# A change to a kernel

A Trainium2 kernel in raw Bass. Each change is traced through the code before it is run; then its result is given, and at the end why.

## The inputs

The reference program's inputs, by name, type and shape:

~~~text
x: float32 [64, 64, 256]
ctx_512: float32 [64, 64, 64]
L0_attn_Wq: float32 [256, 2048]
L0_attn_Wk: float32 [256, 2048]
L0_attn_Wv: float32 [256, 4096]
L0_attn_Wo: float32 [4096, 256]
L0_attn_Wa: float32 [256, 16]
L0_attn_Wb: float32 [256, 16]
L0_attn_qcw: float32 [2048, 4]
L0_attn_qcb: float32 [2048]
L0_attn_kcw: float32 [2048, 4]
L0_attn_kcb: float32 [2048]
L0_attn_vcw: float32 [4096, 4]
L0_attn_vcb: float32 [4096]
L0_ffn_w1: float32 [1024, 256]
L0_ffn_b1: float32 [1024]
L0_ffn_w2: float32 [256, 1024]
L0_ffn_b2: float32 [256]
~~~

## The kernel

This version passes the check below. Parts that the changes do not touch are left out, as marked.

~~~python
from contextlib import ExitStack
import numpy as np
import concourse.bass as bass
from concourse import mybir
ALU = mybir.AluOpType
ACT = mybir.ActivationFunctionType
F32 = mybir.dt.float32
F16 = mybir.dt.float16
AX_X = mybir.AxisListType.X
ds = bass.ds
P = 128
T = 64
E = 256
NB = 64
GT = 512
G = NB * T // GT
NP = GT // P
NH = 16
DK = 128
CD = 64
F = 1024
FB = F // P
WS = 64.0
D8 = 8
BL = 32
# ... lines 26 to 32 left out
C_ID, C_LE, C_UTC, C_MQ = 0, 128, 256, 320
# ... lines 34 to 50 left out
def build(nc, x, ctxT, ctxR, wall, wo, wab, cw, w1, b1, w2, b2, cst, out):
    ctx = ExitStack()
    with ctx:
        def sb(name, shape, dt=F32):
            return ctx.enter_context(nc.sbuf_tensor(name, shape, dt))
        def sem(name):
            return ctx.enter_context(nc.semaphore(name))
        WH = sb("WH", [P, 2, NH * 512], F16)
        WL = sb("WL", [P, 2, NH * 512], F16)
        WO = sb("WO", [P, 2 * NH, E])
        SCR = sb("SCR", [P, 8192])
        CST = sb("CST", [P, NCST])
        CW = sb("CW", [P, NH, 20])
# ... lines 64 to 66 left out
        W1 = sb("W1", [P, 2, F], F16)
        W2 = sb("W2", [P, FB, E], F16)
        B1 = sb("B1", [P, FB])
        B2 = sb("B2", [P, E])
        XP = sb("XP", [P, 2, NP, E])
        XN = sb("XN", [P, 2, NP, E])
        XB = sb("XB", [P, 2, 4, GT + 1], F16)
        XV = sb("XV", [P, 4, GT], F16)
        XK = sb("XK", [P, 4, GT], F16)
        STT6 = sb("STT6", [P, 2, NP, 6])
        MV = sb("MV", [P, 2, NP, 2])
        RSTD = sb("RSTD", [P, 2, NP])
        VE = sb("VE", [P, 2, NP])
        MHALF = sb("MHALF", [P, BL])
# ... lines 81 to 83 left out
        KQ = sb("KQ", [P, 2, 2, GT])
        SQ = sb("SQ", [P, GT])
        NEG = sb("NEG", [P, NP, BL])
        U0S = sb("U0S", [P, NP, T])
        M = sb("M", [P, 2, NP, T])
        KN = sb("KN", [P, 2, BL])
# ... lines 90 to 95 left out
        ONES = sb("ONES", [P, BL])
        VB = sb("VB", [P, 64, 2, 9])
        MX = sb("MX", [P, 2, 8])
# ... lines 99 to 104 left out
        BED = dram("BED", [P, G * 64])
# ... lines 106 to 109 left out
        QND = dram("QND", [NBAT, P, BL])
        X1D = dram("X1D", [G, P, NP, E])
        def scr(lo, n):
            return SCR[:, lo:lo + n]
        V = XN[:, 0].rearrange("p a e -> p (a e)").rearrange("p (b t) -> p b t", t=GT)
        VW = XN[:, 1]
# ... lines 116 to 122 left out
        RHQ = [V.rearrange("p a (h t) -> p (a h) t", t=T), VW.rearrange("p a (h t) -> p (a h) t", t=T)]
# ... lines 124 to 133 left out
        PGV = [scr(4096 + 512 * i, 512).rearrange("p (a k t) -> p a k t", a=NP, k=2) for i in range(2)]
        PGVF = [scr(4096 + 512 * i, 512) for i in range(2)]
        EN = [scr(5120 + 512 * i, 512).rearrange("p (l t) -> p l t", t=T) for i in range(2)]
        T1 = [scr(6144 + 512 * i, 512).rearrange("p (l t) -> p l t", t=T) for i in range(2)]
        EQM = [scr(7168 + 256 * i, 256) for i in range(2)]
        QS = [scr(7680 + 128 * i, 128) for i in range(2)]
        WHF, WLF = [w[:, :, :].rearrange("p c n -> p (c n)").bitcast(F32) for w in (WH, WL)]
        WOF = WO[:, :, :].rearrange("p n e -> p (n e)")
# ... lines 142 to 150 stand in the diff
        QT = [KQ[:, n] for n in range(2)]
        RS = U0S[:, 0, 0:32]
        OB = M[:, 0].rearrange("p a t -> p (a t)").rearrange("p (n d) -> p n d", d=D8)
        ident = CST[:, C_ID:C_ID + 128]
        BANK = [ctx.enter_context(nc.psum_tensor(f"PS{i}", [P, GT], F32)) for i in range(8)]
        PJ = BANK[0:4]
        CH, VWB = BANK[4], BANK[5]
        AC = BANK[6:8]
        psN = CH[:, 0:128].rearrange("p (a t) -> p a t", a=NP)
# ... lines 160 to 166 stand in the diff
                       ld_kn0 ld_kn1 st_pg0 st_pg1 st_qs0 st_qs1 ld_lp ld_bl ld_ql st_le ld_xa st_x1 ld_y0 ld_y1 ld_y2 ld_kg0 ld_kg1 ld_vt0 ld_vt1 st_out0 st_out1 st_out2""",
            "pool": "rstd masked sq lane kg_zero vb_done rstd_a rstd_b hh_done b2_done",
            "act": """xh_done gate_s dec_exp tap0 tap1 tap2 tap3 silu0 silu1 silu2 silu3 vw_ev n_ev qs_ev qt_done xh2 exp_done pt_done gelu_done""",
            "dve": """ln_step xl_done z_done gate_v rhq_done conv0 conv1 conv2 conv3 m_done pg_done xa_done
                      ln_a ln_b xl2 mx_done sub_done rs_done ob_done nrm_done hl_done x3_done zero_e""",
            "pe": """tr_done gate_mm dec_mm proj0 proj1 proj2 proj3 vw_mm nu_mm qs_mm h_mm out_mm gr_mm
                     tr_a tr_b sc_mm pt_mm pv_mm f1_mm f2_mm""",
        }
        names += " ".join(owned.values()).split()
        S = {n: sem(n) for n in names}
# ... lines 177 to 180 left out
        def at(count):
            return count + 1
# ... lines 183 to 185 left out
        def pairs(h, per=1, more=0):
# ... lines 187 to 216 left out
        def _(sp):
# ... lines 218 to 271 left out
            def load_values(w):
# ... lines 273 to 283 left out
                if off % 2 == 0:
# ... lines 285 to 295 left out
                    for n in range(2):
                        src = QND[b].rearrange("o p i -> (o p i)").rearrange("(l n t) -> n l t", n=2, t=T)[n, l0:l0 + 8, :]
# ... lines 298 to 331 left out
            def load_beta(k):
# ... lines 333 to 336 left out
                for q in range(4):
                    src = BED[32 * q:32 * q + 32].rearrange("i (b l) -> b i l", l=BL)[ds(g * 2 + off // 8, 1)]
# ... lines 339 to 352 left out
            def keep(g):
                sp.wait_ge(S["xa_done"], at(g * 2 + 2))
                sp.nop(nofuse=True)
                sp.dma_start(X1D[ds(g, 1)].rearrange("o p n e -> (o p) n e"), XP[:, 0]).then_inc(S["st_x1"], 16)
# ... lines 357 to 361 left out
            def step(v, k):
# ... lines 363 to 368 left out
                if exists(v):
# ... lines 370 to 374 left out
                    if v[1] % NH == 1 and after(v, NH):
                        keep(v[0] + (v[1] // NH - 1))
# ... lines 377 to 389 left out
                if ph == 0 and exists(back(k, 16)):
                    store_lanes(back(k, 16))
                if ph == 0 and exists(back(k, 8)):
                    load_beta(back(k, 8))
# ... lines 394 to 401 stand in the diff
                    sp.wait_ge(S["kg_zero"], at(i + 1))
                else:
                    sp.wait_ge(S["sc_mm"], at(8 * (i - 1)))
                for c in range(2):
                    for r in range(4):
                        for q in range(4):
                            row = 32 * r + D8 * q
                            kv = 4 * c + r
                            sp.dma_start(KG[s][row:row + D8, c, :, q, :],
                                         ctxT[i, D8 * kv:D8 * kv + D8, :].rearrange("d (b t) -> d b t", t=T)).then_inc(S[f"ld_kg{s}"], 16)
            def attended(i):
                s = i % 2
                if i >= 2:
                    sp.wait_ge(S["vb_done"], at(2 * i - 2))
                for n in range(2):
                    sp.dma_start(VTS[s][64 * n:64 * n + 64], ctxR[i]).then_inc(S[f"ld_vt{s}"], 16)
            def rows(i):
                s = i % 3
                sp.wait_ge(S[f"st_out{s}"], at(16 * (i // 3)))
                sp.dma_start(XC[s], X1D[i]).then_inc(S[f"ld_y{s}"], 16)
            def result(i):
# ... lines 423 to 431 stand in the diff
            rows(2)
            for i in range(G):
                if i + 2 < G:
                    keys(i + 2)
                    attended(i + 2)
                result(i)
                if i + 3 < G:
                    rows(i + 3)
# ... lines 440 to 442 left out
        def _(pool):
            start_counts(pool, "pool")
            nc.gpsimd.memset(MHALF[:, :], -0.5).then_inc(S["zeroed"], 1)
# ... lines 446 to 449 left out
            for g in range(G):
                pool.wait_ge(S["ln_step"], at(g * 13 + 9))
                nc.gpsimd.tensor_tensor(RSTD[:, 0], VE[:, 0], MHALF[:, 0:NP], ALU.pow).then_inc(S["rstd"], 1)
            pool.wait_ge(S["tern_sum"], 2)
            nc.gpsimd.partition_all_reduce(SMALL[:, 2:4], SMALL[:, 0:2], P, bass.bass_isa.ReduceOp.add).then_inc(S["tern_all"], 1)
            for g in range(G):
                for p in range(NP):
                    for n in range(2):
                        pool.wait_ge(S["dec_exp"], at(8 * g + 2 * p + n + 1))
                        eq = EQB[g % 2][:, 8 * n:8 * n + 8, p, :]
                        nc.gpsimd.tensor_tensor(eq, eq, CST[:, C_MQ:C_MQ + 64][:, None, :].broadcast_to([P, 8, T]), ALU.mult).then_inc(S["masked"], 1)
            def lanes_begin(k):
                def done(n):
# ... lines 463 to 534 left out
            def value_blocks(i):
                pool.wait_ge(S[f"ld_vt{i % 2}"], at(32 * (i // 2) + 32))
                if i >= 2:
                    pool.wait_ge(S["pv_mm"], at(4 * i - 4))
                for n in range(2):
                    pool.wait_ge(S["vb_done"], at(2 * i + n))
# ... lines 541 to 570 stand in the diff
            A_ = nc.scalar
            def split(n):
                act.wait_ge(LW[n % 4], 16 * (n // 4 + 1))
                A_.activation(WH[:, n // 4, (n % 4) * 2048:(n % 4 + 1) * 2048], SCR[:, (n % 4) * 2048:(n % 4 + 1) * 2048],
                              ACT.Copy, scale=WS).then_inc(S["w_hi"], 1)
            for g in range(G):
# ... lines 577 to 580 left out
                for c in range(2):
                    act.wait_ge(S["tr_done"], at(2 * g + c + 1))
                    A_.activation(XB[:, s, c, 0:GT], PJ[2 * s + c][:, :], ACT.Copy).then_inc(S["xh_done"], 1)
# ... lines 584 to 586 left out
            A_.activation(GEX[:, 0], LTA, ACT.Exp, scale=-1.0).then_inc(S["gate_s"], 1)
            A_.activation(GEX[:, 1], ZG[:, :, 16:32], ACT.Exp, scale=-1.0).then_inc(S["gate_s"], 1)
            act.wait_ge(S["gate_v"], at(3))
            A_.activation(LTA, GEX[:, 0], ACT.Ln).then_inc(S["gate_s"], 1)
            for g in range(G):
# ... lines 592 to 595 left out
                for p in range(NP):
                    for n in range(2):
                        act.wait_ge(S["dec_mm"], at(8 * g + 2 * p + n + 1))
                        A_.activation(EQB[g % 2][:, 8 * n:8 * n + 8, p, :], PJ[2 * (p % 2) + n][:, :].rearrange("p (h t) -> p h t", h=8),
                                      ACT.Exp).then_inc(S["dec_exp"], 1)
            def tap(h, b):
# ... lines 602 to 604 left out
                A_.activation(Y[:, b, :], PJ[b][:, :], ACT.Identity, scale=CW[:, h[1] % NH, cw0 + 3:cw0 + 4],
                              bias=CW[:, h[1] % NH, cw0 + 4:cw0 + 5]).then_inc(S[f"tap{b}"], 1)
# ... lines 607 to 616 left out
            def values(w, half):
# ... lines 618 to 622 left out
                for i in range(2):
                    a = 2 * half + i
                    l = 4 * (off % 8) + a
                    ins = A_.activation(VW[:, a, :], VWB[:, E * i:E * i + E], ACT.Copy, scale=KN[:, kn, l:l + 1])
                ins.then_inc(S["vw_ev"], 1)
            def inverse_parts(v):
# ... lines 629 to 631 left out
                A_.activation(U0S[:, :, :], psU, ACT.Copy).then_inc(S["n_ev"], 1)
            def query_sums(k):
                s = k[1] % 2
                act.wait_ge(S["qs_mm"], heads(k, 1, 1))
                act.wait_ge(S[f"st_qs{s}"], pairs(k, 16))
                A_.activation(QS[s], psQ, ACT.Copy).then_inc(S["qs_ev"], 1)
# ... lines 638 to 662 left out
            schedule(act, step)
            def queries(i):
                for c in range(2):
                    act.wait_ge(S["tr_a"], at(2 * i + c + 1))
# ... lines 667 to 677 stand in the diff
                    act.wait_ge(S["sub_done"], at(n + 1))
                    A_.activation(ES[n % 8], ES[n % 8], ACT.Exp, scale=float(D8) ** -0.5).then_inc(S["exp_done"], 1)
            def transposed(i, u):
                for j in range(2):
                    n = 16 * i + 2 * u + j
# ... lines 683 to 706 stand in the diff
            V_ = nc.vector
            dve.wait_ge(S["ld_const"], 80)
            V_.tensor_copy(ABH[:, :, :], AB32[:, :, :]).then_inc(S["conv_scaled"], 1)
            cwv = CW[:, :, :].rearrange("p h (b n) -> p (h b) n", n=5)[:, :, 0:4]
            V_.tensor_scalar(cwv, cwv, 1.0 / WS, None, ALU.mult).then_inc(S["conv_scaled"], 1)
            dve.wait_ge(S["conv_scaled"], 2)
            V_.tensor_tensor(ABL[:, :, :], AB32[:, :, :], ABH[:, :, :], ALU.subtract).then_inc(S["conv_scaled"], 1)
            V_.memset(XB[:, :, :, GT:GT + 1], 0.0).then_inc(S["conv_scaled"], 1)
            def pair_stats(done, n0, src):
                dve.wait_ge(S[done], at(n0))
                for p in range(NP):
                    V_.bn_stats(STT6[:, 0, p, :], src[:, p, :]).then_inc(S[done], 1)
            def norm_stats(done, n0):
                dve.wait_ge(S[done], at(n0 + 4))
                dve.nop(nofuse=True)
                for p in range(NP):
                    V_.bn_aggr(MV[:, 0, p, :], STT6[:, 0, p, :]).then_inc(S[done], 1)
                dve.wait_ge(S[done], at(n0 + 8))
                V_.tensor_scalar(VE[:, 0], MV[:, 0, :, 1], 1e-5, None, ALU.add).then_inc(S[done], 1)
            def norm_apply(done, src, dst):
                for p in range(NP):
                    V_.tensor_scalar(dst[:, p, :], src[:, p, :], MV[:, 0, p, 0:1], RSTD[:, 0, p:p + 1], ALU.subtract, ALU.mult).then_inc(S[done], 1)
            def low_parts(g):
                s = g % 2
                for c in range(2):
                    dve.wait_ge(S["xh_done"], at(2 * g + c + 1))
                    V_.tensor_tensor(XB[:, s, 2 + c, 0:GT], PJ[2 * s + c][:, :], XB[:, s, c, 0:GT], ALU.subtract).then_inc(S["xl_done"], 1)
            def gates_in(g):
                dve.wait_ge(S["gate_mm"], at(g + 1))
                V_.tensor_copy(ZG[:, NP * g:NP * g + NP, :], BANK[4 + g % 2][:, 0:128].rearrange("p (a n) -> p a n", a=NP)).then_inc(S["z_done"], 1)
# ... lines 737 to 802 left out
            def conv(h, b, m):
# ... lines 804 to 808 left out
                pv = PJ[b][:, :].rearrange("p (n t) -> p n t", t=T)
# ... lines 810 to 812 left out
            def state_product(v):
# ... lines 814 to 818 left out
                V_.tensor_tensor(M[:, v[1] % 2], psU, T1[u][:, l0:l0 + 4, :], ALU.mult).then_inc(S["m_done"], 1)
            def decayed_grams(k):
                s = k[1] % 2
                dve.wait_ge(S["gr_mm"], heads(k, 1, 1))
                dve.wait_ge(S[f"ld_eq{s}"], pairs(k, 16, 16))
                dve.wait_ge(S[f"st_pg{s}"], pairs(k, 16))
                V_.tensor_tensor(PGK[s].rearrange("p (a k t) -> p a k t", a=NP, k=2), gram,
                                 EQM[s].rearrange("p (a t) -> p a t", a=NP)[:, :, None, :].broadcast_to([P, NP, 2, T]), ALU.mult).then_inc(S["pg_done"], 1)
            def residual(g):
                dve.wait_ge(S["out_mm"], at(g * NH + NH))
                dve.wait_ge(S["ld_xa"], at(g * 16 + 16))
                for n in range(2):
                    xv = XP[:, 0, 2 * n:2 * n + 2, :].rearrange("p a e -> p (a e)")
                    V_.tensor_tensor(xv, AC[n][:, :], xv, ALU.add).then_inc(S["xa_done"], 1)
            def step(v, k):
# ... lines 834 to 845 left out
                if exists(back(k)):
                    decayed_grams(back(k))
                if exists(k):
                    for m in (1, 2, 3):
# ... lines 850 to 886 stand in the diff
                dve.wait_ge(S["rs_done"], at(n + 1))
                dve.wait_ge(S["nrm_done"], at(n))
                V_.tensor_tensor(OB[:, :, :], pv[:, :, 0:8], RS[:, :][:, :, None].broadcast_to([P, 32, D8]), ALU.mult).then_inc(S["ob_done"], 1)
# ... lines 890 to 943 stand in the diff
            mm = nc.tensor.matmul
            pe.wait_ge(S["ld_const"], 80)
            pe.wait_ge(S["conv_scaled"], 4)
            def transposes(g):
# ... lines 948 to 951 left out
                for c in range(2):
                    for p in range(NP):
                        ins = nc.tensor.transpose(PJ[2 * s + c][:, P * p:P * p + P], XN[:, s, p, P * c:P * c + P], ident)
                    ins.then_inc(S["tr_done"], 1)
            def gates(g):
# ... lines 957 to 960 left out
                for p in range(NP):
                    for n in range(2):
                        k = 0
                        for c in range(2):
                            for xi, wt in ((c, ABH), (2 + c, ABH), (c, ABL)):
                                o = P * p + 1 - n
                                ins = mm(BANK[4 + s][:, 32 * p + 16 * n:32 * p + 16 * n + 16], XB[:, s, xi, o:o + P], wt[:, c, 16 * n:16 * n + 16],
                                         start=(k == 0), stop=(k == 5))
                                k += 1
                ins.then_inc(S["gate_mm"], 1)
# ... lines 971 to 988 left out
            def project(h, b, xb, loaded):
# ... lines 990 to 993 left out
                for c in range(2):
                    for wt, xi in ((WH, c), (WH, 2 + c), (WL, c)):
                        ins = mm(PJ[b][:, :], wt[:, c, w0:w0 + P], xb[:, xi, :], start=(n == 0), stop=(n == 5))
                        n += 1
                ins.then_inc(S[f"proj{b}"], 1)
            def values(w, half):
# ... lines 1000 to 1003 left out
                for i in range(2):
                    a = 2 * half + i
                    for n in range(2):
                        ins = mm(VWB[:, E * i:E * i + E], V[:, n, P * a:P * a + P], WO[:, 2 * (w[1] % NH) + n, :], start=(n == 0), stop=(n == 1))
# ... lines 1008 to 1013 left out
            def off_diagonal(v):
# ... lines 1015 to 1018 left out
                for a in range(NP):
                    for n in range(2):
                        r = 64 * n
                        ins = mm(psN[r + 32:r + 64, a, :], PGV[s][r:r + 32, a, 0, 32:64], EN[u][r:r + 32, l0 + a, 0:32],
                                 start=True, stop=True, tile_position=(r, r + 32))
            def query_sums(k):
                pe.wait_ge(S["sq"], heads(k, 1, 1))
                pe.nop(nofuse=True)
                for a in range(NP):
                    ins = mm(psQ[32 * a:32 * a + 32, :], ONES[:, :], SQ[:, P * a:P * a + P], start=True, stop=True, tile_position=(0, 32 * a))
                ins.then_inc(S["qs_mm"], 1)
            def diagonal(v):
                u, s, l0 = (v[1] // 2) % 2, v[1] % 2, 4 * (v[1] % 2)
                for a in range(NP):
                    for n in range(2):
                        b = slice(64 * n, 64 * n + 64)
                        ins = mm(psU[b, a, :], EN[u][b, l0 + a, :], PGV[s][b, a, 1, :], start=(a == 0), stop=False,
                                 tile_position=(64 * n, 64 * n), skip_group_check=True)
                ins.then_inc(S["nu_mm"], 1)
            def correction(v, k):
# ... lines 1039 to 1042 left out
                for a in range(NP):
                    for n in range(2):
                        lo, hi = 64 * n, 64 * n + 32
                        ins = mm(psU[lo:lo + 32, a, :], NEG[hi:hi + 32, a, :], U0S[hi:hi + 32, a, :], start=False, stop=True,
                                 tile_position=(hi, lo), skip_group_check=True)
                ins.then_inc(S["h_mm"], 1)
            def outputs(w):
# ... lines 1050 to 1055 left out
                for a in range(NP):
                    for n in range(2):
                        b = slice(64 * n, 64 * n + 64)
                        ins = mm(AC[a // 2][b, E * (a % 2):E * (a % 2) + E], M[b, off % 2, a, :], VW[b, a, :],
                                 start=(off % NH == 0 and a % 2 == 0), stop=(off % NH == NH - 1), tile_position=(64 * n, 64 * n), skip_group_check=True)
                ins.then_inc(S["out_mm"], 1)
            def grams(v, k):
# ... lines 1063 to 1070 left out
                for a in range(NP):
                    for n in range(2):
                        c0 = P * a + 64 * n
                        ins = mm(gram[64 * n:64 * n + 64, a], KQ[:, s, 0, c0:c0 + 64], KQ[:, s, :, c0:c0 + 64], start=True, stop=True)
                ins.then_inc(S["gr_mm"], 1)
# ... lines 1076 to 1102 left out
            pe.wait_ge(S["conv0"], at(3 * NHEADS))
            pe.wait_ge(S["conv1"], at(3 * NHEADS))
            pe.wait_ge(S["conv2"], at(3 * NHEADS))
            pe.wait_ge(S["conv3"], at(3 * NHEADS))
            pe.wait_ge(S["m_done"], at(NHEADS))
# ... lines 1108 to 1122 stand in the diff
                for c in range(2):
                    for n in range(2):
# ... lines 1125 to 1153 stand in the diff
                    for q in range(4):
# ... lines 1155 to 1187 stand in the diff
                    if u == 0 and last:
# ... lines 1189 to 1218 stand in the diff
    import concourse.bacc as _bacc
    from concourse import mybir as _mybir
    from concourse.bass_utils import run_bass_kernel_spmd as _run
    a = {k: _np.asarray(v) for k, v in inp.items()}
    x = a["x"].reshape(G, NP, P, E).transpose(0, 2, 1, 3)
    c = a["ctx_512"]
    ctxT = c.reshape(G, 8 * T, CD).transpose(0, 2, 1)
    ctxR = c.reshape(G, 8, T, CD).transpose(0, 2, 1, 3)
    wq = a["L0_attn_Wq"].reshape(E, NH, DK)
    wk = a["L0_attn_Wk"].reshape(E, NH, DK)
    wv = a["L0_attn_Wv"].reshape(E, NH, 2 * DK)
    wall = _np.concatenate([wq, wk, wv], axis=2).reshape(2, P, NH * 512)
    wo = a["L0_attn_Wo"].reshape(2 * NH, P, E).transpose(1, 0, 2)
# ... lines 1232 to 1236 left out
    w1 = a["L0_ffn_w1"].T.reshape(2, P, F).transpose(1, 0, 2).reshape(P, 2 * F)
    w2 = a["L0_ffn_w2"].T.reshape(FB, P, E).transpose(1, 0, 2).reshape(P, FB * E)
    b1 = a["L0_ffn_b1"].reshape(FB, P).T
    b2 = _np.broadcast_to(a["L0_ffn_b2"][None, :], (P, E))
    vals = dict(x=x, ctxT=ctxT, ctxR=ctxR, wall=wall, wo=wo, wab=wab, cw=cw, w1=w1, b1=b1, w2=w2, b2=b2, cst=constants())
# ... lines 1242 to 1247 left out
    out = nc.dram_tensor("out", (G, P, NP, E), _mybir.dt.float32, kind="ExternalOutput").ap()
    build(nc, *args, out)
    r = _run(nc, [arrays], core_ids=[0])
    y = r.results[0]["out"]
    return y.transpose(0, 2, 1, 3).reshape(NB, T, E)
~~~

## The check

Each version is built for the chip and then run in the instruction-level simulator with its race detector on. The run must end, and the outputs must be finite and agree with the reference within bounds. A version can fail by a data race, a semaphore race, a deadlock, NaN or inf, wrong values, a read of memory that it has not written, or a refusal by the build. The simulator fills memory that was never written with NaN and refuses most reads of bytes that still belong to an earlier tile. The race detector takes semaphore waits and drains, with what follows from them, as order. Queue order serves between TensorE's matmuls and transposes, except in the row-tile case below; on another engine it does not order a compute instruction's write after an earlier compute instruction's read, whatever the distance. It also counts as data races, when nothing orders them, two engines on one PSUM bank and 32-partition quadrant, reads included; two matmuls from different row tiles of one tiling mode into one bank and quadrant; and two Pool instructions in which different Q7 cores both read or both write the same 16 partitions, the cores being counted from each operand's start partition. A wait on an engine's compute instruction covers its earlier compute instructions. Most reads of SBUF or PSUM bytes last written under another tensor's name are refused, padding included.

## Change 1, to the kernel above

~~~diff
--- before.py
+++ after.py
@@ -142,9 +142,9 @@
         KG = [f.rearrange("p (c b g t) -> p c b g t", c=2, b=8, g=4) for f in (scr(0, 4096), WLF[:, 0:4096])]
         ES = [WLF[:, 4096 + 512 * n:4608 + 512 * n] for n in range(8)]
         PT = [WHF[:, 512 * n:512 * n + 512].rearrange("p (q s) -> p q s", q=4) for n in range(8)]
-        HH = WHF[:, 4096:6144].bitcast(F16).rearrange("p (f t) -> p f t", f=FB)
-        HL = WHF[:, 6144:8192].bitcast(F16).rearrange("p (f t) -> p f t", f=FB)
-        H = WOF[:, 0:4096].rearrange("p (f t) -> p f t", f=FB)
+        HH = [WHF[:, 4096 + 1024 * n:5120 + 1024 * n].bitcast(F16).rearrange("p (f t) -> p f t", f=4) for n in range(2)]
+        HL = [WHF[:, 6144 + 1024 * n:7168 + 1024 * n].bitcast(F16).rearrange("p (f t) -> p f t", f=4) for n in range(2)]
+        H = [WOF[:, 2048 * n:2048 * n + 2048].rearrange("p (f t) -> p f t", f=4) for n in range(2)]
         XC = [WOF[:, 4096 + 1024 * n:5120 + 1024 * n].rearrange("p (a e) -> p a e", e=E) for n in range(3)]
         VBS = [VB, scr(4096, 1152).rearrange("p (n g d) -> p n g d", g=2, d=9)]
         VTS = [XVF[:, 512 * n:512 * n + 512].rearrange("p (b c) -> p b c", c=CD) for n in range(2)]
@@ -160,7 +160,9 @@
         psU = CH[:, 128:384].rearrange("p (a t) -> p a t", a=NP)
         psQ = CH[:, 384:512]
         gram = CH[:, :].rearrange("p (a k t) -> p a k t", a=NP, k=2)
-        SCB, TRB, PVB = BANK[0:2], BANK[2:4], BANK[4:6]
+        SCB, TRB = [BANK[0:2], BANK[2:4]], BANK[4:6]
+        PVB, F2B = BANK[6], BANK[7]
+        HT = GT // 2
         names = "ld_const ld_wo ld_w0 ld_w1 ld_w2 ld_w3 ld_tern w_split w_hi tern_sum tern_all tern_done zeroed conv_scaled".split()
         owned = {
             "sync": """ld_x0 ld_x1 st_xh0 st_xh1 st_eq0 st_eq1 st_be ld_xv ld_xk ld_eq0 ld_eq1 ld_pv0 ld_pv1 ld_en0 ld_en1 ld_t0 ld_t1
@@ -394,8 +396,6 @@
                 if ph == 2 and exists(back(k, 8)):
                     load_query_sums(back(k, 8))
             schedule(sp, step)
-            keep(G - 1)
-            sp.wait_ge(S["st_x1"], at(16 * G))
             def keys(i):
                 s = i % 2
                 if i < 2:
@@ -423,9 +423,11 @@
                 s = i % 3
                 sp.wait_ge(S["x3_done"], at(2 * i + 2))
                 sp.dma_start(out[i], XC[s]).then_inc(S[f"st_out{s}"], 16)
+            keys(0)
+            keep(G - 1)
+            attended(0)
+            sp.wait_ge(S["st_x1"], at(16 * G))
             rows(0)
-            keys(0)
-            attended(0)
             rows(1)
             keys(1)
             attended(1)
@@ -541,30 +543,40 @@
                     nc.gpsimd.tensor_copy(VBS[i % 2][64 * n:64 * n + 64, :, n, 0:8],
                                           VTS[i % 2][64 * n:64 * n + 64].rearrange("p b (k d) -> p (b k) d", d=D8)).then_inc(S["vb_done"], 1)
                 pool.wait_ge(S["vb_done"], at(2 * i + 2))
-            def rstd(i, side, ln, done):
-                pool.wait_ge(S[ln], at(13 * i + 9))
-                nc.gpsimd.tensor_tensor(RSTD[:, side], VE[:, side], MHALF[:, 0:NP], ALU.pow).then_inc(S[done], 1)
-            def biased(i):
-                pool.wait_ge(S["ln_b"], at(13 * i + 13))
-                for n in range(2):
-                    xv = XC[i % 3][:, 2 * n:2 * n + 2, :]
-                    nc.gpsimd.tensor_tensor(xv, xv, B2[:, :][:, None, :].broadcast_to([P, 2, E]), ALU.add).then_inc(S["b2_done"], 1)
-            def high_parts(i):
-                for f in range(FB):
-                    pool.wait_ge(S["gelu_done"], at(FB * i + f + 1))
-                    if f == 0:
-                        pool.wait_ge(S["f2_mm"], at(FB * i))
-                    nc.gpsimd.tensor_copy(HH[:, f, :], H[:, f, :]).then_inc(S["hh_done"], 1)
-            rstd(0, 0, "ln_a", "rstd_a")
+            def rstd_rows(i):
+                pool.wait_ge(S["ln_a"], at(13 * i + 9))
+                nc.gpsimd.tensor_tensor(RSTD[:, 0], VE[:, 0], MHALF[:, 0:NP], ALU.pow).then_inc(S["rstd_a"], 1)
+            def rstd_half(i, hf):
+                cols = slice(2 * hf, 2 * hf + 2)
+                pool.wait_ge(S["ln_b"], at(7 * (2 * i + hf) + 5))
+                nc.gpsimd.tensor_tensor(RSTD[:, 1, cols], VE[:, 1, cols], MHALF[:, 0:2], ALU.pow).then_inc(S["rstd_b"], 1)
+            def biased(i, hf):
+                pool.wait_ge(S["ln_b"], at(7 * (2 * i + hf) + 7))
+                xv = XC[i % 3][:, 2 * hf:2 * hf + 2, :]
+                nc.gpsimd.tensor_tensor(xv, xv, B2[:, :][:, None, :].broadcast_to([P, 2, E]), ALU.add).then_inc(S["b2_done"], 1)
+            def high_parts(i, hf):
+                n = 2 * i + hf
+                for f in range(4):
+                    pool.wait_ge(S["gelu_done"], at(4 * n + f + 1))
+                    pool.wait_ge(S["f2_mm"], at(max(n - 1, 0)))
+                    nc.gpsimd.tensor_copy(HH[hf][:, f, :], H[hf][:, f, :]).then_inc(S["hh_done"], 1)
+            rstd_rows(0)
             value_blocks(0)
             for i in range(G + 1):
-                if i:
-                    rstd(i - 1, 1, "ln_b", "rstd_b")
-                    high_parts(i - 1)
-                    biased(i - 1)
-                if i + 1 < G:
-                    rstd(i + 1, 0, "ln_a", "rstd_a")
+                live, last, following = i < G, i > 0, i + 1 < G
+                if last:
+                    high_parts(i - 1, 0)
+                    rstd_half(i - 1, 1)
+                if following:
+                    rstd_rows(i + 1)
+                if last:
+                    biased(i - 1, 1)
+                    high_parts(i - 1, 1)
+                if following:
                     value_blocks(i + 1)
+                if live:
+                    rstd_half(i, 0)
+                    biased(i, 0)
         @block.scalar
         def _(act):
             start_counts(act, "act")
@@ -667,11 +679,11 @@
                     if i >= 2:
                         act.wait_ge(S["sc_mm"], at(8 * i - 8))
                     A_.activation(QT[i % 2][:, c, :], TRB[c][:, :], ACT.Copy).then_inc(S["qt_done"], 1)
-            def ffn_rows(i):
-                for c in range(2):
-                    act.wait_ge(S["tr_b"], at(2 * i + c + 1))
-                    act.wait_ge(S["f1_mm"], at(FB * i))
-                    A_.activation(XB[:, 0, c, 0:GT], TRB[c][:, :], ACT.Copy).then_inc(S["xh2"], 1)
+            def ffn_rows(i, hf):
+                n = 2 * i + hf
+                act.wait_ge(S["tr_b"], at(n + 1))
+                act.wait_ge(S["f1_mm"], at(4 * max(n - 1, 0)))
+                A_.activation(XB[:, hf, 0:2, 0:HT], TRB[1][:, :].rearrange("p (c t) -> p c t", c=2), ACT.Copy).then_inc(S["xh2"], 1)
             def exponentials(i, u):
                 for j in range(2):
                     n = 16 * i + 2 * u + j
@@ -683,24 +695,30 @@
                     act.wait_ge(S["pt_mm"], at(n + 1))
                     act.wait_ge(S["pv_mm"], at(4 * i + u // 2 - 1))
                     A_.activation(PT[n % 8], TRB[j][:, :].rearrange("p (q s) -> p q s", q=4), ACT.Copy).then_inc(S["pt_done"], 1)
-            def gelus(i):
-                for f in range(FB):
-                    act.wait_ge(S["f1_mm"], at(FB * i + f + 1))
-                    act.wait_ge(S["hl_done"], at(FB * (i - 1) + f + 1 if i else 0))
-                    A_.activation(H[:, f, :], TRB[f % 2][:, :], ACT.Gelu, bias=B1[:, f:f + 1]).then_inc(S["gelu_done"], 1)
+            def gelus(i, hf):
+                n = 2 * i + hf
+                for f in range(4):
+                    act.wait_ge(S["f1_mm"], at(4 * n + f + 1))
+                    act.wait_ge(S["hl_done"], at(4 * max(n - 1, 0)))
+                    for e in range(2):
+                        cols = slice(HT * e, HT * e + HT)
+                        ins = A_.activation(H[hf][:, f, cols], TRB[f % 2][:, cols], ACT.Gelu, bias=B1[:, 2 * f + e:2 * f + e + 1])
+                    ins.then_inc(S["gelu_done"], 1)
             queries(0)
-            for i in range(G):
+            for i in range(G + 1):
+                live, last, following = i < G, i > 0, i + 1 < G
                 for u in range(8):
-                    if u == 3 and i:
-                        gelus(i - 1)
-                    if u == 7 and i + 1 < G:
+                    if live:
+                        exponentials(i, u)
+                        transposed(i, u)
+                    if u in (0, 4) and last:
+                        gelus(i - 1, u // 4)
+                    if u == 2 and last:
+                        ffn_rows(i - 1, 1)
+                    if u == 5 and following:
                         queries(i + 1)
-                    exponentials(i, u)
-                    transposed(i, u)
-                    if u == 1 and i:
-                        ffn_rows(i - 1)
-            ffn_rows(G - 1)
-            gelus(G - 1)
+                    if u == 6 and live:
+                        ffn_rows(i, 0)
         @block.vector
         def _(dve):
             start_counts(dve, "dve")
@@ -850,37 +868,51 @@
                         conv(k, 3, m)
             schedule(dve, step)
             residual(G - 1)
-            def sums(i, side, ln, pairs):
-                if pairs[0] == 0:
-                    dve.wait_ge(S[ln], at(13 * i))
-                for p in pairs:
-                    V_.bn_stats(STT6[:, side, p, :], XC[i % 3][:, p, :]).then_inc(S[ln], 1)
-            def moments(i, side, ln):
-                dve.wait_ge(S[ln], at(13 * i + 4))
+            def arrived(i):
+                dve.wait_ge(S[f"ld_y{i % 3}"], at(16 * (i // 3) + 16))
+                dve.wait_ge(S["ln_a"], at(13 * i))
                 for p in range(NP):
-                    V_.bn_aggr(MV[:, side, p, :], STT6[:, side, p, :]).then_inc(S[ln], 1)
-                dve.wait_ge(S[ln], at(13 * i + 8))
-                V_.tensor_scalar(VE[:, side], MV[:, side, :, 1], 1e-5, None, ALU.add).then_inc(S[ln], 1)
-            def normalized(i, side, ln, rstd, tr):
-                dve.wait_ge(S[rstd], at(i + 1))
-                dve.wait_ge(S[tr], at(2 * i))
+                    V_.bn_stats(STT6[:, 0, p, :], XC[i % 3][:, p, :]).then_inc(S["ln_a"], 1)
+                dve.wait_ge(S["ln_a"], at(13 * i + 4))
                 for p in range(NP):
-                    V_.tensor_scalar(XN[:, side, p, :], XC[i % 3][:, p, :], MV[:, side, p, 0:1], RSTD[:, side, p:p + 1],
-                                     ALU.subtract, ALU.mult).then_inc(S[ln], 1)
-            def shifted_scores(i, u):
-                for j in range(2):
-                    n = 16 * i + 2 * u + j
-                    dve.wait_ge(S["sc_mm"], at(8 * i + u + 1))
-                    dve.wait_ge(S["sub_done"], at(n - 1) if n >= 2 else at(0))
-                    V_.tensor_reduce(MX[:, j, :], SCB[j][:, :].rearrange("p (n t) -> p n t", t=T), AX_X, ALU.max).then_inc(S["mx_done"], 1)
-                    dve.wait_ge(S["mx_done"], at(n + 1))
-                    if n >= 8:
-                        dve.wait_ge(S["pt_mm"], at(n - 7))
-                    V_.tensor_tensor(ES[n % 8].rearrange("p (n t) -> p n t", t=T), SCB[j][:, :].rearrange("p (n t) -> p n t", t=T),
-                                     MX[:, j, :][:, :, None].broadcast_to([P, 8, T]), ALU.subtract).then_inc(S["sub_done"], 1)
+                    V_.bn_aggr(MV[:, 0, p, :], STT6[:, 0, p, :]).then_inc(S["ln_a"], 1)
+                dve.wait_ge(S["ln_a"], at(13 * i + 8))
+                V_.tensor_scalar(VE[:, 0], MV[:, 0, :, 1], 1e-5, None, ALU.add).then_inc(S["ln_a"], 1)
+            def normalized(i):
+                dve.wait_ge(S["rstd_a"], at(i + 1))
+                dve.wait_ge(S["tr_a"], at(2 * i))
+                for p in range(NP):
+                    V_.tensor_scalar(XN[:, 0, p, :], XC[i % 3][:, p, :], MV[:, 0, p, 0:1], RSTD[:, 0, p:p + 1],
+                                     ALU.subtract, ALU.mult).then_inc(S["ln_a"], 1)
+            def moments(i, hf):
+                n = 2 * i + hf
+                dve.wait_ge(S["ln_b"], at(7 * n + 2))
+                for p in (2 * hf, 2 * hf + 1):
+                    V_.bn_aggr(MV[:, 1, p, :], STT6[:, 1, p, :]).then_inc(S["ln_b"], 1)
+                dve.wait_ge(S["ln_b"], at(7 * n + 4))
+                cols = slice(2 * hf, 2 * hf + 2)
+                V_.tensor_scalar(VE[:, 1, cols], MV[:, 1, cols, 1], 1e-5, None, ALU.add).then_inc(S["ln_b"], 1)
+            def normalized_half(i, hf):
+                n = 2 * i + hf
+                dve.wait_ge(S["rstd_b"], at(n + 1))
+                dve.wait_ge(S["tr_b"], at(max(n - 1, 0)))
+                for p in (2 * hf, 2 * hf + 1):
+                    V_.tensor_scalar(XN[:, 1, p, :], XC[i % 3][:, p, :], MV[:, 1, p, 0:1], RSTD[:, 1, p:p + 1],
+                                     ALU.subtract, ALU.mult).then_inc(S["ln_b"], 1)
+            def shifted_scores(i, u, j):
+                n = 16 * i + 2 * u + j
+                src = SCB[u % 2][j][:, :].rearrange("p (n t) -> p n t", t=T)
+                dve.wait_ge(S["sc_mm"], at(8 * i + u + 1))
+                dve.wait_ge(S["sub_done"], at(max(n - 1, 0)))
+                V_.tensor_reduce(MX[:, j, :], src, AX_X, ALU.max).then_inc(S["mx_done"], 1)
+                dve.wait_ge(S["mx_done"], at(n + 1))
+                if n >= 8:
+                    dve.wait_ge(S["pt_mm"], at(n - 7))
+                V_.tensor_tensor(ES[n % 8].rearrange("p (n t) -> p n t", t=T), src,
+                                 MX[:, j, :][:, :, None].broadcast_to([P, 8, T]), ALU.subtract).then_inc(S["sub_done"], 1)
             def attended(i, p):
                 n = 4 * i + p
-                pv = PVB[p % 2][:, 0:288].rearrange("p (n d) -> p n d", d=9)
+                pv = PVB[:, 0:288].rearrange("p (n d) -> p n d", d=9)
                 dve.wait_ge(S["pv_mm"], at(n + 1))
                 dve.wait_ge(S["ob_done"], at(n))
                 V_.reciprocal(RS[:, :], pv[:, :, 8]).then_inc(S["rs_done"], 1)
@@ -890,54 +922,59 @@
                 dve.wait_ge(S["ob_done"], at(n + 1))
                 V_.tensor_tensor(XC[i % 3][:, p, :], XC[i % 3][:, p, :], OB[:, :, :].rearrange("p n d -> p (n d)"), ALU.add).then_inc(S["nrm_done"], 1)
                 dve.wait_ge(S["nrm_done"], at(n + 1))
-                sums(i, 1, "ln_b", (p,))
-            def low_rows(i):
-                for c in range(2):
-                    dve.wait_ge(S["xh2"], at(2 * i + c + 1))
-                    dve.wait_ge(S["f1_mm"], at(FB * i))
-                    V_.tensor_tensor(XB[:, 0, 2 + c, 0:GT], TRB[c][:, :], XB[:, 0, c, 0:GT], ALU.subtract).then_inc(S["xl2"], 1)
-            def low_gelus(i, fs):
-                for f in fs:
-                    dve.wait_ge(S["hh_done"], at(FB * i + f + 1))
-                    V_.tensor_tensor(HL[:, f, :], H[:, f, :], HH[:, f, :], ALU.subtract).then_inc(S["hl_done"], 1)
-            def results(i):
-                dve.wait_ge(S["f2_mm"], at(FB * i + FB))
-                for n in range(2):
-                    xv = XC[i % 3][:, 2 * n:2 * n + 2, :]
-                    dve.wait_ge(S["b2_done"], at(2 * i + n + 1))
-                    V_.tensor_tensor(xv, AC[n][:, :].rearrange("p (a e) -> p a e", a=2), xv, ALU.add).then_inc(S["x3_done"], 1)
-            def arrived(i):
-                dve.wait_ge(S[f"ld_y{i % 3}"], at(16 * (i // 3) + 16))
-                sums(i, 0, "ln_a", range(NP))
-                moments(i, 0, "ln_a")
+                dve.wait_ge(S["ln_b"], at(7 * (n // 2)))
+                V_.bn_stats(STT6[:, 1, p, :], XC[i % 3][:, p, :]).then_inc(S["ln_b"], 1)
+            def low_rows(i, hf):
+                n = 2 * i + hf
+                dve.wait_ge(S["xh2"], at(n + 1))
+                dve.wait_ge(S["f1_mm"], at(4 * max(n - 1, 0)))
+                V_.tensor_tensor(XB[:, hf, 2:4, 0:HT], TRB[1][:, :].rearrange("p (c t) -> p c t", c=2), XB[:, hf, 0:2, 0:HT], ALU.subtract).then_inc(S["xl2"], 1)
+            def low_gelus(i, hf):
+                n = 2 * i + hf
+                for f in range(4):
+                    dve.wait_ge(S["hh_done"], at(4 * n + f + 1))
+                    V_.tensor_tensor(HL[hf][:, f, :], H[hf][:, f, :], HH[hf][:, f, :], ALU.subtract).then_inc(S["hl_done"], 1)
+            def results(i, hf):
+                n = 2 * i + hf
+                dve.wait_ge(S["f2_mm"], at(n + 1))
+                xv = XC[i % 3][:, 2 * hf:2 * hf + 2, :]
+                dve.wait_ge(S["b2_done"], at(n + 1))
+                V_.tensor_tensor(xv, F2B[:, :].rearrange("p (a e) -> p a e", a=2), xv, ALU.add).then_inc(S["x3_done"], 1)
             arrived(0)
-            normalized(0, 0, "ln_a", "rstd_a", "tr_a")
-            for i in range(G + 1):
-                live, last, following = i < G, i > 0, i + 1 < G
+            normalized(0)
+            for i in range(G + 2):
+                live, last, following = i < G, 0 < i <= G, i + 1 < G
                 for u in range(8):
                     if live:
-                        shifted_scores(i, u)
-                    if u == 0 and last:
+                        shifted_scores(i, u, 0)
+                    if u == 3 and last:
+                        low_rows(i - 1, 1)
+                    if u == 7 and live:
+                        low_rows(i, 0)
+                    if live:
+                        shifted_scores(i, u, 1)
+                    if u == 0 and i >= 2:
+                        results(i - 2, 1)
+                    if u == 1 and last:
                         attended(i - 1, 3)
-                        moments(i - 1, 1, "ln_b")
-                    if u == 1 and last:
-                        normalized(i - 1, 1, "ln_b", "rstd_b", "tr_b")
+                        moments(i - 1, 1)
                     if u == 2 and last:
-                        low_rows(i - 1)
-                    if u in (2, 4, 6) and live:
+                        normalized_half(i - 1, 1)
+                        low_gelus(i - 1, 0)
+                    if u in (3, 5, 7) and live:
                         attended(i, u // 2 - 1)
-                    if u == 3 and last:
-                        low_gelus(i - 1, range(0, 3))
+                    if u == 3 and following:
+                        arrived(i + 1)
                     if u == 4 and last:
-                        low_gelus(i - 1, range(3, 6))
-                    if u == 5 and following:
-                        arrived(i + 1)
-                    if u == 5 and last:
-                        low_gelus(i - 1, range(6, 8))
-                    if u == 6 and following:
-                        normalized(i + 1, 0, "ln_a", "rstd_a", "tr_a")
-                    if u == 7 and last:
-                        results(i - 1)
+                        results(i - 1, 0)
+                    if u == 4 and following:
+                        normalized(i + 1)
+                    if u == 5 and live:
+                        moments(i, 0)
+                    if u == 6 and live:
+                        normalized_half(i, 0)
+                    if u == 6 and last:
+                        low_gelus(i - 1, 1)
         @block.tensor
         def _(pe):
             start_counts(pe, "pe")
@@ -1108,15 +1145,21 @@
             pe.wait_ge(S["xa_done"], at(2 * G))
             pe.wait_ge(S["tern_done"], 7)
             pe.wait_ge(S["vw_ev"], at(2 * NHEADS))
-            def rows_transposed(i, side, ln, done):
-                pe.wait_ge(S[ln], at(13 * i + 13))
+            def rows_transposed(i):
+                pe.wait_ge(S["ln_a"], at(13 * i + 13))
                 for c in range(2):
                     for p in range(NP):
-                        ins = nc.tensor.transpose(TRB[c][:, P * p:P * p + P], XN[:, side, p, P * c:P * c + P], ident)
-                    ins.then_inc(S[done], 1)
+                        ins = nc.tensor.transpose(TRB[c][:, P * p:P * p + P], XN[:, 0, p, P * c:P * c + P], ident)
+                    ins.then_inc(S["tr_a"], 1)
+            def half_transposed(i, hf):
+                pe.wait_ge(S["ln_b"], at(7 * (2 * i + hf) + 7))
+                for c in range(2):
+                    for a in range(2):
+                        ins = nc.tensor.transpose(TRB[1][:, HT * c + P * a:HT * c + P * a + P], XN[:, 1, 2 * hf + a, P * c:P * c + P], ident)
+                ins.then_inc(S["tr_b"], 1)
             def scores(i, u):
                 p, h = u // 2, u % 2
-                pe.wait_ge(S["sub_done"], at(16 * i + 2 * u))
+                pe.wait_ge(S["sub_done"], at(max(16 * i + 2 * u - 2, 0)))
                 if u == 0:
                     pe.wait_ge(S["qt_done"], at(2 * i + 2))
                     pe.wait_ge(S[f"ld_kg{i % 2}"], at(512 * (i // 2) + 512))
@@ -1125,29 +1168,30 @@
                         b = 2 * p + n
                         for j in range(2):
                             r = 2 * h + j
-                            ins = mm(SCB[j][64 * n:64 * n + 64, 256 * c:256 * c + 256], QT[i % 2][32 * r:32 * r + 32, c, T * b:T * b + T],
+                            ins = mm(SCB[h][j][64 * n:64 * n + 64, 256 * c:256 * c + 256], QT[i % 2][32 * r:32 * r + 32, c, T * b:T * b + T],
                                      KG[i % 2][32 * r:32 * r + 32, c, b].rearrange("p g t -> p (g t)"), start=True, stop=True, tile_position=(32 * r, 64 * n))
                 ins.then_inc(S["sc_mm"], 1)
             def transposes_of(i, u):
-                if u == 2 and i:
-                    pe.wait_ge(S["xl2"], at(2 * i))
-                if u == 3 and i:
-                    pe.wait_ge(S["gelu_done"], at(FB * i))
-                if u == 7 and i + 1 < G:
+                if u in (1, 5) and i:
+                    pe.wait_ge(S["gelu_done"], at(4 * (2 * i - 2 + u // 4) + 4))
+                if u == 6 and i + 1 < G:
                     pe.wait_ge(S["qt_done"], at(2 * i + 4))
                 for j in range(2):
                     n = 16 * i + 2 * u + j
                     pe.wait_ge(S["exp_done"], at(n + 1))
                     if n >= 2:
                         pe.wait_ge(S["pt_done"], at(n - 1))
+                    if j == 1 and u == 3 and i:
+                        pe.wait_ge(S["xl2"], at(2 * i))
+                    if j == 1 and u == 7:
+                        pe.wait_ge(S["xl2"], at(2 * i + 1))
                     for q in range(4):
                         ins = nc.tensor.transpose(TRB[j][:, P * q:P * q + P], ES[n % 8][:, P * q:P * q + P], ident)
                     ins.then_inc(S["pt_mm"], 1)
             def weighted(i, p):
                 n = 4 * i + p
                 pe.wait_ge(S["pt_done"], at(4 * n + 4))
-                if n >= 2:
-                    pe.wait_ge(S["ob_done"], at(n - 1))
+                pe.wait_ge(S["ob_done"], at(n))
                 if p == 0:
                     pe.wait_ge(S["vb_done"], at(2 * i + 2))
                 for r in range(4):
@@ -1155,33 +1199,39 @@
                         kv = 4 * (q // 2) + r
                         for b2 in range(2):
                             col = (2 * kv + q % 2) * 18
-                            ins = mm(PVB[p % 2][64 * b2:64 * b2 + 64, col:col + 18], PT[(4 * n + r) % 8][:, q, 64 * b2:64 * b2 + 64],
+                            ins = mm(PVB[64 * b2:64 * b2 + 64, col:col + 18], PT[(4 * n + r) % 8][:, q, 64 * b2:64 * b2 + 64],
                                      VBS[i % 2][:, 8 * (2 * p + b2) + kv].rearrange("p g d -> p (g d)"), start=True, stop=True)
                 ins.then_inc(S["pv_mm"], 1)
-            def hidden(i, fs):
+            def hidden(i, hf):
+                n = 2 * i + hf
+                pe.wait_ge(S["xl2"], at(n + 1))
+                for f in range(4):
+                    if f >= 2:
+                        pe.wait_ge(S["gelu_done"], at(4 * n + f - 1))
+                    for e in range(2):
+                        k = 0
+                        for c in range(2):
+                            for xi in (c, 2 + c):
+                                ins = mm(TRB[f % 2][:, HT * e:HT * e + HT], W1[:, c, P * (2 * f + e):P * (2 * f + e) + P], XB[:, hf, xi, 0:HT],
+                                         start=(k == 0), stop=(k == 3))
+                                k += 1
+                    ins.then_inc(S["f1_mm"], 1)
+            def summed(i, hf, fs):
+                n = 2 * i + hf
                 for f in fs:
+                    pe.wait_ge(S["hl_done"], at(4 * n + f // 2 + 1))
                     if f == 0:
-                        pe.wait_ge(S["xl2"], at(2 * i + 2))
-                    if f >= 2:
-                        pe.wait_ge(S["gelu_done"], at(FB * i + f - 1))
-                    k = 0
-                    for c in range(2):
-                        for xi in (c, 2 + c):
-                            ins = mm(TRB[f % 2][:, :], W1[:, c, P * f:P * f + P], XB[:, 0, xi, 0:GT], start=(k == 0), stop=(k == 3))
-                            k += 1
-                    ins.then_inc(S["f1_mm"], 1)
-            def summed(i, fs):
-                for f in fs:
-                    pe.wait_ge(S["hl_done"], at(FB * i + f + 1))
-                    if f == 0:
-                        pe.wait_ge(S["x3_done"], at(2 * i))
-                    for p in range(NP):
+                        pe.wait_ge(S["x3_done"], at(n))
+                    for a in range(2):
                         for k, ht in enumerate((HH, HL)):
-                            ins = mm(AC[p // 2][:, E * (p % 2):E * (p % 2) + E], ht[:, f, P * p:P * p + P], W2[:, f, :],
-                                     start=(f == 0 and k == 0 and p % 2 == 0), stop=(f == FB - 1 and k == 1), skip_group_check=True)
+                            c0 = HT * (f % 2) + P * a
+                            ins = mm(F2B[:, E * a:E * a + E], ht[hf][:, f // 2, c0:c0 + P], W2[:, f, :],
+                                     start=(f == 0 and k == 0 and a == 0), stop=(f == FB - 1 and k == 1), skip_group_check=True)
+                if fs[-1] == FB - 1:
                     ins.then_inc(S["f2_mm"], 1)
-            rows_transposed(0, 0, "ln_a", "tr_a")
+            rows_transposed(0)
             scores(0, 0)
+            scores(0, 1)
             for i in range(G + 1):
                 live, last, following = i < G, i > 0, i + 1 < G
                 for u in range(8):
@@ -1189,30 +1239,35 @@
                         weighted(i - 1, 3)
                     if u in (2, 4, 6) and live:
                         weighted(i, u // 2 - 1)
-                    if u == 3 and last:
+                    if u < 6 and live:
+                        scores(i, u + 2)
+                    if u >= 6 and following:
+                        scores(i + 1, u - 6)
+                    if live:
+                        transposes_of(i, u)
+                    if u in (0, 4) and last:
+                        if live:
+                            pe.wait_ge(S["pt_done"], at(16 * i + 2 * u + 2))
+                        hidden(i - 1, u // 4)
+                    if u == 2 and last:
+                        summed(i - 1, 0, range(0, 4))
                         if live:
                             pe.wait_ge(S["pt_done"], at(16 * i + 6))
-                        hidden(i - 1, range(0, 4))
-                    if u == 7 and following:
+                        else:
+                            pe.wait_ge(S["gelu_done"], at(8 * i - 4))
+                        half_transposed(i - 1, 1)
+                    if u == 3 and last:
+                        summed(i - 1, 0, range(4, 8))
+                    if u == 5 and following:
+                        pe.wait_ge(S["pt_done"], at(16 * i + 12))
+                        rows_transposed(i + 1)
+                    if u == 6 and last:
+                        summed(i - 1, 1, range(0, 4))
+                    if u == 6 and live:
                         pe.wait_ge(S["pt_done"], at(16 * i + 14))
-                        rows_transposed(i + 1, 0, "ln_a", "tr_a")
+                        half_transposed(i, 0)
                     if u == 7 and last:
-                        summed(i - 1, range(5, 8))
-                    if u < 7 and live:
-                        scores(i, u + 1)
-                    if u == 7 and following:
-                        scores(i + 1, 0)
-                    if u == 3 and last:
-                        hidden(i - 1, range(4, 8))
-                    if live:
-                        transposes_of(i, u)
-                    if u == 1 and last:
-                        pe.wait_ge(S["pt_done"], at(16 * i + 4) if live else at(16 * i))
-                        rows_transposed(i - 1, 1, "ln_b", "tr_b")
-                    if u == 5 and last:
-                        summed(i - 1, range(0, 2))
-                    if u == 6 and last:
-                        summed(i - 1, range(2, 5))
+                        summed(i - 1, 1, range(4, 8))
 _NAMES = ["x", "ctxT", "ctxR", "wall", "wo", "wab", "cw", "w1", "b1", "w2", "b2", "cst"]
 def kernel(**inp):
     import numpy as _np
~~~

### Trace

1. Hunks in the diff's order:
- Views: `HH`, `HL` and `H` become two half-token buffers each (1024, 1024 and 2048 fp32 columns).
- Banks: scores on 0-3, `TRB` 4-5, `PVB` 6, `F2B` 7.
- Sync: `keys(0)` moves before `keep(G - 1)`, `attended(0)` after it, and the `st_x1` wait just before `rows(0)`.
- Pool: half-wise `rstd_half`, `biased`, `high_parts` in a new order.
- ScalarE: half-wise `ffn_rows` and `gelus`, new slots.
- VectorE: `ln_b` counts 7 per half; `low_rows`, `low_gelus`, `results` are halved; one extra trip.
- TensorE: scores run two units ahead; `half_transposed`, `hidden` and `summed` work on halves.

2. Views. `HH[1]` ends at 4096+2048=6144 and `HL[1]` at 8192. Each bitcast gives 2048 fp16 = 4 × 512. `H[1]` ends at 4096, where `XC[0]` begins. Nothing overlaps.

3. Sync. Does `attended(0)` overwrite `XVF` too early? `keep(G - 1)` first waits `xa_done` at 2G, which follows the last `out_mm`, so earlier PE reads are over. `rows(0)` reads `X1D` only after the full `st_x1`. `keys(0)` now rests on `kg_zero`. The zeroing is in omitted lines, but that write covers the same buffer and must itself follow its old readers. No printed line contradicts this.

4. Score banks. `scores(i,u+2)` reuses `SCB[u%2]` and waits `sub_done` 16i+2(u+2)-2 = 16i+2u+2, both subtractions of unit u. At u=6, `scores(i+1,0)` waits 16i+14, the same rule. The first two units wait 0 and use fresh banks after the conv waits. Could row tiles collide in one bank? Bank (h,j) always receives r=2h+j, so one row group only.

5. `TRB[1]` has many users. On trip i, unit 2, `half_transposed(i-1,1)` waits `pt_done` 16i+6, the copy of n=16i+5. ScalarE copies after `tr_b` 2i, VectorE subtracts after `xh2` 2i, and unit 3, j=1 waits `xl2` 2i. At unit 6, `half_transposed(i,0)` waits `pt_done` 16i+14, and unit 7, j=1 waits `xl2` 2i+1. `rows_transposed(i+1)` at unit 5 waits `pt_done` 16i+12; unit 6 then waits `qt_done` 2i+4. Each PSUM reader is cleared before the next writer.

6. Hidden. n=2i-2 runs after unit 0 with `pt_done` 16i+2; unit 1 waits `gelu_done` 4n+4. Within it, f=2 waits 4n+1, the gelu of f=0 on the same bank. On trip G the `pt_done` wait is skipped: can `TRB` still be in use? `weighted(G-1,3)` sits under `if u == 0 and last:` and waits `pt_done` 16G first. The unit 2 transpose waits `gelu_done` 8G-4 = 4(2G-2)+4, which closes the drain trip.

7. `start` flags. The e=1 group in `hidden` starts after e=0 has ended. In `summed`, only f=0,k=0,a=0 starts; the Trainium skill's PSUM page says `first_mm` clears the bits of the whole bank on the written quadrants, so a=1 overwrites first and then adds. That is the intended sum.

8. Indices. Feature block 2f+e lands in `H[hf][:, f, HT*e:]` with bias column 2f+e. `summed` reads block f//2 at HT*(f%2)+P*a with `W2[:, f]`. The transposed half puts channel half c at HT*c and token block a at P*a, matching XB[c] and its reader.

9. Reuse of half buffers. XB[hf] waits `f1_mm` 4(n-1), the end of half n-2. H waits `hl_done` 4(n-1). HH waits `f2_mm` n-1, which is n-2 finished since `f2_mm` rises once per half. Is HL covered? VectorE waits `hh_done`, and Pool passed the `f2_mm` wait before that copy. Closed by that chain.

10. `ln_b`. Per half: 2 stats + 2 aggregates + 1 add + 2 normalizations = 7. `attended(i,2)` waits 7(2i+1), after `normalized_half(i,0)` at unit 6. Pool waits 7n+5, VectorE `rstd_b` n+1, PE 7n+7. XN half waits `tr_b` n-1, the reader of n-2. Consistent, n=0 included.

11. PV and output. Single `PVB`: `weighted` waits `ob_done` n, after both reads of it. `F2B`: half n waits `x3_done` n. For trip i, `results(i-2,1)` is at unit 0, before `summed(i-1,0)`; `results(i-1,0)` at unit 4, before `summed(i-1,1)` at unit 6. Sync `result(i)` waits 2i+2, both halves. `biased` waits 7n+7, so normalization has read XC, and `b2_done` n+1 gates the final add.

12. Is there a wait cycle? Trip i, unit 2: PE `summed(i-1,0)` needs `low_gelus`, behind `normalized_half(i-1,1)`, which needs Pool `rstd_half` after `high_parts(i-1,0)`, fed by unit 0 gelus; all earlier. Unit 3, j=1 needs `low_rows`, needing ScalarE's unit 2 copy and `half_transposed`; earlier. Unit 6: `rstd_half(i,0)` is behind `high_parts(i-1,1)` (gelus of unit 4) and `value_blocks(i+1)`, needing `pv_mm` 4i from unit 0 and `attended(i+1)`, issued after `result(i-2)`, satisfied at unit 0. `arrived(i+1)` at unit 3 needs `rows(i+1)`, likewise behind `result(i-2)`. No cycle.

13. Drain. Trip G: gelus at units 0 and 4, `low_rows` at 3, `low_gelus` at 2 and 6, `results(G-1,0)` at 4; trip G+1 runs `results(G-1,1)`. Pool's trip G covers both last halves. All 2G outputs are made.

14. First PSUM use. Bank 4 is now written by `rows_transposed(0)` behind `m_done`, `conv*`, `xa_done`, `vw_ev` and `ln_a` 13. The last `psU` reader is the M product itself; the residual ends bank 6 and 7 reads.

15. Nothing found fails. The riskiest new access is the shared use of `TRB[1]`, closed mainly by the `xl2` waits in `transposes_of` and `hidden`, the `gelu_done` waits, and the `pt_done` waits before the half transposes of live trips; the residual doubt is the unseen zeroing behind the earlier `keys(0)`. The forecast is a pass.

Verdict before the run: it passes the check (chance of passing: 83 in 100).

### Result

The version passed the check. It also gave the right result on a Trainium2 chip.

## Why change 1 passed

A near version failed with a data race:

~~~text
RaceCondition: Single-core race (core 0)
WRITE(XV) without proper synchronization with prior op READ(XV) which is PE instruction #10153, but this WRITE is only synchronized with PE instructions through #10098. The current op is SDMA packets on HWDGE queue of SP (qSPDynamicHW) engines 0,1,2,3,4,5,6,7,8,9,10,11,12,13,14,15 (#1256 on engine 0).
Prior Instruction I-17086 :  PE Matmult out=[dt.float32@PS1_set:[[512, 128], [1, 512]]] in=[dt.float16@XV_set:[[2048, 128], [1, 512]], dt.float16@WL_set+7552:[[16384, 128], [1, 128]]] start_tensor_calc=False stop_tensor_calc=False tile_size=(128, 128) tile_position=(0, 0) 
[cut]
~~~

From that version to this one:

~~~diff
--- before.py
+++ after.py
@@ -425,6 +425,6 @@
                 sp.dma_start(out[i], XC[s]).then_inc(S[f"st_out{s}"], 16)
             keys(0)
+            keep(G - 1)
             attended(0)
-            keep(G - 1)
             sp.wait_ge(S["st_x1"], at(16 * G))
             rows(0)
~~~

`VTS` views `XVF`, and the message shows that this memory is `XV`. `attended(0)` overwrites it with no wait of its own, because `if i >= 2:` skips `vb_done`. The line that protects it is `keep(G - 1)`, now issued just before it on the sync queue. That call waits `xa_done` at 2G. `residual(G - 1)` reaches this count only after `out_mm` at G*NH, and by the check's rule a wait on an engine's compute instruction covers its earlier compute instructions. The last projections read `XV` earlier on TensorE (likely, since the schedule is left out).

The near version issued `attended(0)` before `keep(G - 1)`. Its message names the pair: an SP-queue DMA write of `XV` against PE #10153, a matmul reading `XV` and `WL` into PS1, the form `project` issues for bank 1. The write was ordered only through #10098. The only differing lines swap these two calls. In the kernel before the change, `keep(G - 1)` and the `st_x1` wait stood before every tail load.

`keys(0)` may precede `keep` because it waits `kg_zero`; what stands behind that count is left out. The deciding rule comes from the check's text and the message.

The trace in hindsight. Step 3 decided it: it asked whether `attended(0)` overwrites `XVF` too early and closed that with `xa_done` at 2G behind the last `out_mm`, which the near run bears out. Recounts agree: 7 `ln_b` increments per half, `xl2` at 2i and 2i+1, `pt_done` at 16i+6, 16i+12 and 16i+14, `pv_mm` at 4i. Step 3 rested on left-out lines for the zeroing behind `kg_zero` and for the definition of `XVF`. The pass settles the doubt about `keys(0)` for the simulator; the chip run showed only a right result. Step 15 named `TRB[1]` as the riskiest access, and no run of a version without its waits is given.

To carry over. When buffer loads are moved ahead of a call on the same DMA-issuing queue, check whether that call's semaphore wait was the only order between the old buffer's last TensorE reads and the new write, especially where the load's own wait is skipped on its first trips.
